# A change to a kernel

A Trainium2 kernel in Tile. Each change is traced through the code before it is run; then its result is given, and at the end why.

## The inputs

From the reference program:

~~~python
kernel_name = 'mk_adj_resnorm_d4_adj_512_a36b6e'
~~~

The reference program's inputs, by name, type and shape:

~~~text
x: float32 [2708, 512]
adj: float32 [2708, 2708]
L1_gnn_W_sa: float32 [512, 512]
L1_gnn_a_sa: float32 [1, 1024]
L1_gnn_W_gcnb: float32 [512, 512]
L1_gnn_b_gcnb: float32 [512]
L1_gnn_Wa: float32 [1, 1024]
L1_gnn_ba: float32 [1]
L1_gnn_Wb: float32 [1, 1024]
L1_gnn_bb: float32 [1]
L2_gnn_weight: float32 [4, 512, 512]
L3_gnn_W: float32 [512, 512]
L3_gnn_b: float32 [512]
~~~

## The kernel

This version passes the check below. Parts that the changes do not touch are left out, as marked.

~~~python
from contextlib import ExitStack
import concourse.bass as bass
import concourse.tile as tile
from concourse import mybir
from concourse._compat import with_exitstack
from concourse.masks import make_identity
F32 = mybir.dt.float32
BF = mybir.dt.bfloat16
AF = mybir.ActivationFunctionType
ALU = mybir.AluOpType
P = 128
EPS = 1e-5
NH = 1354
KT = 11
RANGES = [(0, 384), (384, 384), (768, 256), (1024, 330)]
RANGES0 = [(768, 256), (0, 384), (384, 384), (1024, 330)]
PLAIN = dict(P1=0, P7=1, P5=2, P6=3, P4=4, P3=5, P2=6)
FIRST = [("11", "B11", "a"), ("12", "B21", "a"), ("11", "B12", "b"), ("12", "B22", "b"),
# ... lines 19 to 29 stand in the diff
    nc = tc.nc
    N, D = x.shape
    NT = 2 * KT
    DC = D // P
    HD = D // 2
    assert N == 2 * NH and D == 512
    const = ctx.enter_context(tc.tile_pool(name="const", bufs=1))
    feat = ctx.enter_context(tc.tile_pool(name="feat", bufs=1))
    pool = ctx.enter_context(tc.tile_pool(name="pool", bufs=1))
    small = ctx.enter_context(tc.tile_pool(name="small", bufs=6))
    psum = ctx.enter_context(tc.tile_pool(name="psum", bufs=1, space=bass.MemoryType.PSUM))
    dram = ctx.enter_context(tc.tile_pool(name="dram", bufs=1, space=bass.MemoryType.DRAM))
    ident = const.tile([P, P], F32, name="ident")
# ... lines 43 to 54 left out
    gate = const.tile([P, NT, 2], F32, name="gate")
    rcol = const.tile([P, NT, 2], F32, name="rcol")
    rdeg = const.tile([P, NT], F32, name="rdeg")
    wab_sb = const.tile([P, 2 * DC, 2], F32, name="wab_sb")
# ... lines 59 to 73 stand in the diff
        return pool.tile([P, 384], F32, name=nm, tag="ring", bufs=RING)
    def tmp(nm):
        return pool.tile([P, 384], F32, name=nm, tag="tmp", bufs=NTMP)
    def trans(nm):
        return pool.tile([P, 384], F32, name=nm, tag="ring", bufs=RING)
    def nat(nm):
        return pool.tile([P, D], F32, name=nm, tag="nat", bufs=6)
    def mask_tile():
        return pool.tile([P, 384], BF, name="mask", tag="mask", bufs=6)
    def bank(nm, shape=None):
        return psum.tile(shape or [P, D], F32, name=nm, tag="x", bufs=8)
    events = []
# ... lines 86 to 136 stand in the diff
        q = x_source(src, k)[("B11", "B12", "B21", "B22").index(s)]
        t = b12_tile(k) if s == "B12" else new_x(s, k)
        eng.dma_start(out=t[:w], in_=q)
    def next_x(base, src, sums=0.95, halves=-0.25):
        q = nc.gpsimd
        for k in range(KT):
            f = k / KT
            if (k * P) < RANGES[-1][0]:
# ... lines 145 to 148 left out
                at(base - 0.85 + f, lambda k=k: x_load(src, k, "B21", q))
                at(base + 0.1 + f, lambda k=k: x_last(k))
            else:
                at(base + halves + 0.05 * (k - 8), lambda k=k: x_load(src, k, "B22", q))
# ... lines 153 to 173 stand in the diff
            pb = base + 7 * r - plain
            ph = PLAIN
            ks = range(nk)
            def load(ij, k, R0=R0, n=n, r=r, plain=plain):
                hi, hj = int(ij[0]) - 1, int(ij[1]) - 1
                w = wt(k)
# ... lines 180 to 196 stand in the diff
            def comb(dst, a, b, op, k, n=n, r=r, R0=R0):
                w = wt(k)
# ... lines 199 to 204 stand in the diff
            cw = {"s3": 0.3, "s1": 1.25, "s2": 2.1, "s4": 4.3}
            pw = {ij: (p + 0.3, f) for ij, (p, f) in when.items()}
            if plain:
                when = {"11": (-4.0, 0.2), "12": (-3.8, 0.2), "21": (-2.4, 0.4), "22": (-1.6, 0.4)}
                pw = {"11": (-0.9, 0.6), "12": (-0.3, 0.6), "21": (3.3, 0.9), "22": (4.1, 0.9)}
# ... lines 210 to 217 stand in the diff
                f = 0.75 * k / nk
                at(pb + cw["s3"] + f, lambda k=k, comb=comb: comb("s3", "11", "21", ALU.subtract, k))
                at(pb + cw["s1"] + f, lambda k=k, comb=comb: comb("21", "21", "22", ALU.add, k))
                at(pb + cw["s2"] + f, lambda k=k, comb=comb: comb("11", "21", "11", ALU.subtract, k))
                at(pb + cw["s4"] + f, lambda k=k, comb=comb: comb("11", "12", "11", ALU.subtract, k))
            B = {}
            def step(p, k, k0, k1, B=B, n=n, r=r):
                home, start = {"P1": ("u", 1), "P6": ("u", 0), "P7": ("c", 1), "P4": ("c", 0), "P5": ("d", 1),
                               "P3": ("d", 0), "P2": ("a", 1)}[p]
                w = wt(k)
                for c in range(2):
                    if k == k0 and start:
                        B[home, c] = bank("acc" + home)
                    nc.tensor.matmul(B[home, c][:, :n], X[STAT[p], k][:w, c * P : (c + 1) * P],
                                     A[r, MOV[p], k][:w, :n], start=bool(start and k == k0), stop=k == k1,
                                     skip_group_check=True)
            def plain_step(i, k, B=B, n=n, r=r):
                ij, st, home = FIRST[i]
# ... lines 236 to 241 left out
            if plain:
                for i in range(8):
                    for k in ks:
                        at(pb + i + k / nk, lambda i=i, k=k, step=plain_step: step(i, k))
            for p, i in ph.items() if not plain else ():
# ... lines 247 to 253 stand in the diff
                    at(pb + pos[k], lambda p=p, k=k, step=step, o=order: step(p, k, o[0], o[-1]))
            T = {}
            C = {}
# ... lines 257 to 260 left out
            def add(nm, t, other, h, e, T=T, B=B, C=C, n=n):
                for c in range(2):
                    o = B[other, c] if len(other) == 1 else T[other, c]
                    d = T[t, c] if nm == t else tmp(nm)
                    nc.vector.tensor_tensor(d[:, :n], T[t, c][:, :n], o[:, :n], ALU.add)
                    T[nm, c] = d
                    if h is not None:
                        C[h, 2 * e + c] = d
# ... lines 269 to 293 left out
    def layernorm(dsts, y, w, on_scalar=False):
        st = small.tile([P, 6], F32, name="st")
# ... lines 296 to 303 left out
        for d, c0, c1 in dsts:
# ... lines 305 to 308 left out
    def targets(t, direct, nm):
        if direct:
            k = t % KT
            return [(new_x("B11", k), 0, HD), (b12_tile(k), HD, D)]
        o = nat(nm)
        return [(o, 0, D)]
    def store(dst, dsts, w):
        for d, c0, c1 in dsts:
            nc.gpsimd.dma_start(out=dst[:, c0:c1], in_=d[:w])
    def cols(dsts, c):
        for d, c0, c1 in dsts:
            if c0 <= c * P < c1:
                return d[:, c * P - c0 : (c + 1) * P - c0]
    def untranspose(C, h, lo, w):
        ps = bank("ps_n")
        for c in range(DC):
            nc.tensor.transpose(ps[:w, c * P : (c + 1) * P], C[h, c][:, lo : lo + w], ident)
        return ps
    def transposed(dsts, w):
        ps = bank("ps_t", [P, DC, P])
        for c in range(DC):
            nc.tensor.transpose(ps[:, c, :w], cols(dsts, c)[:w], ident[:w, :w])
        t = pool.tile([P, DC, P], F32, name="xT", tag="xT", bufs=2)
        nc.scalar.copy(t[:, :, :w], ps[:, :, :w])
        return t
# ... lines 334 to 347 stand in the diff
    V = {}
    def tiles_of(R0, n):
# ... lines 350 to 356 stand in the diff
    def count_mask(R0, n, h, i, t=None, on_vector=False):
        w = wt(i % KT)
        t = cnt.pop((R0, h, i)) if t is None else t
# ... lines 360 to 374 left out
    def count_row(R0, n, h):
        ts = tiles_of(R0, n)
        r = small.tile([P, 2, 4], F32, name="r", bufs=2)
        ps = cnt.pop(h)
# ... lines 379 to 385 left out
    def spread_row(R0, n, h):
        r = cnt.pop((R0, h))
        pr = bank("pr")
        for j, q in enumerate(tiles_of(R0, n)):
# ... lines 390 to 400 stand in the diff
    def prep0(r, R0, n, h, hj, k, a):
        w = wt(k)
        t = trans("s")
        nc.vector.scalar_tensor_tensor(t[:w, :n], a[:w, :n], 0.0, row[R0, h][:w, :n], ALU.is_gt, ALU.mult)
        nc.vector.tensor_tensor(a[:w, :n], a[:w, :n], t[:w, :n], ALU.add)
    def run_sums(R0, n, h, after, quarters=True):
        ps = bank("rs", [P, 4])
# ... lines 408 to 411 left out
        ts = list(range(R0 // P, (R0 + n + P - 1) // P))
# ... lines 413 to 444 left out
    def done0(p0, dp, last, R0, n, h, C, tiles):
        for i, (t, lo, w) in enumerate(tiles):
            got = {}
            def a(t=t, got=got):
                got["x"] = fetch(X0[t])
            def b(t=t, lo=lo, w=w, got=got):
                ps = untranspose(C, h, lo, w)
                y = got["x"]
                nc.vector.scalar_tensor_tensor(y[:w], ps[:w], rd[t][:w], y[:w], ALU.mult, ALU.add)
                o = targets(t, last and not h, "o")
                layernorm(o, y, w, not last)
                store(X1[t], o, w)
            p = p0 + dp * i
# ... lines 458 to 464 stand in the diff
        for n in range(2):
            v = nat("va")
            nc.scalar.dma_start(out=v, in_=bcast(a_sa[:, n * D : (n + 1) * D], D))
            for c in range(DC):
                nc.vector.scalar_tensor_tensor(y, ws[c], 1.0, v, ALU.mult, ALU.mult,
# ... lines 470 to 484 stand in the diff
    for k in range(KT):
        f = k / KT
        at(-5.0 + f, lambda k=k: x0_load(k, "B11"))
        at(-4.5 + 0.3 * f, lambda k=k: x0_load(k, "B21"))
        at(-4.0 + 0.3 * f, lambda k=k: x0_load(k, "B12"))
        at(-3.0 + 0.3 * f, lambda k=k: x0_load(k, "B22"))
# ... lines 491 to 517 stand in the diff
            nc.vector.tensor_scalar(gate_x[:, q, j], sc[:, q, 2 + j], bab_sb[:, j : j + 1], None, ALU.add)
        s01 = small.tile([P, 4], F32, name="s01", bufs=2)
        nc.vector.tensor_scalar(s01[:, :m], sc[:, q, 0], 0.01, None, ALU.mult)
# ... lines 521 to 527 left out
    got1 = {}
    i = 0
    for R0, n in RANGES:
        for h in (1, 0):
# ... lines 532 to 541 stand in the diff
            h = int(ij[0]) - 1
# ... lines 543 to 549 stand in the diff
                nc.vector.scalar_tensor_tensor(d[:w, :n], a[:w, :n], 0.0, d[:w, :n], ALU.not_equal, ALU.add)
        for ij, p in (("11", -0.6), ("21", 0.05), ("22", 1.05), ("12", 3.6)):
            for k in range(KT):
                at(pb + p + 0.8 * k / KT, lambda ij=ij, k=k: tally(ij, k))
        def end(h):
            d = deg.pop((R0, h))
            ps = bank("ds", [P, 4])
            for i, q in enumerate(ts):
                wq = wt(q)
                nc.tensor.matmul(ps[:wq, i : i + 1], d[:, q * P - R0 : q * P - R0 + wq], ones_f, start=True, stop=True)
            for i, q in enumerate(ts):
                wq = wt(q)
# ... lines 562 to 568 stand in the diff
        for i, (t, lo, w) in enumerate(tiles):
            def b(t=t, lo=lo, w=w):
                pz = bank("pz", [P, 2])
                for c in range(DC):
                    nc.tensor.matmul(pz[:w], C[h, c][:, lo : lo + w], wab_sb[:, c, :], start=c == 0,
                                     stop=c == DC - 1)
                nc.vector.tensor_tensor(gate[:w, t, :], pz[:w], gate_x[:w, t, :], ALU.add)
                nc.scalar.activation(gate[:w, t, :], gate[:w, t, :], AF.Sigmoid)
                px = dense(lambda c: C[h, c][:, lo : lo + w], W[1], w)
                y = nat("y")
                nc.vector.tensor_tensor(y[:w], px[:w], vec[1][:w], ALU.add)
# ... lines 580 to 594 stand in the diff
        t = hj * KT + k
        e, f = trans("e"), trans("f")
        nc.scalar.activation(e[:w, :n], row[R0, h][0][:w, :n], AF.Exp, bias=neg_s[:w, t : t + 1])
        nc.scalar.activation(f[:w, :n], row[R0, h][1][:w, :n], AF.Exp, bias=neg_s01[:w, t : t + 1])
        nc.vector.tensor_tensor(e[:w, :n], e[:w, :n], f[:w, :n], ALU.min)
# ... lines 600 to 606 stand in the diff
            nc.vector.tensor_tensor(o, s, eps_col[:w, t : t + 1], ALU.add)
            nc.vector.reciprocal(o, o)
            nc.vector.tensor_tensor(o, o, gate[:w, t, 0:1], ALU.mult)
# ... lines 610 to 613 left out
    def done2(p0, dp, last, R0, n, h, C, tiles):
        gots = []
        for i, (t, lo, w) in enumerate(tiles):
            got = {}
            gots.append(got)
            def a(t=t, got=got):
                got["xb"] = fetch(XB[t])
            def b(t=t, lo=lo, w=w, got=got):
                px = dense(lambda c: C[h, c][:, lo : lo + w], W[2], w)
                y = got["xb"]
                nc.vector.scalar_tensor_tensor(y[:w], px[:w], rd[t][:w], y[:w], ALU.mult, ALU.add)
            def c(t=t, w=w, got=got):
                nc.scalar.activation(got["xb"][:w], got["xb"][:w], AF.Sigmoid)
            def d(t=t, w=w, got=got):
                got["x1"] = fetch(X1[t])
                y = got["x1"]
                nc.vector.tensor_tensor(y[:w], y[:w], got["xb"][:w], ALU.add)
                layernorm([(y, 0, D)], y, w)
# ... lines 632 to 645 stand in the diff
            q = p0 + g * m + 0.02 + 0.04 * i
            at(p - 0.3, a)
            at(p, b)
            at(q, c)
            at(q + 0.1, d)
# ... lines 651 to 729 stand in the diff
        if p < START:
            strict = len(nc.cur_bb.bb.instructions)
    last = {}
    for n, i in enumerate(list(nc.cur_bb.bb.instructions)[:3 * strict]):
        if i.engine in last:
            tc.add_manual_dep(i, last[i.engine].name,
# ... lines 736 to 739 left out
def kernel(x, adj, L1_gnn_W_sa, L1_gnn_a_sa, L1_gnn_W_gcnb, L1_gnn_b_gcnb, L1_gnn_Wa, L1_gnn_ba, L1_gnn_Wb,
# ... lines 741 to 761 left out
    for name, a in host.items():
        a = np.ascontiguousarray(a)
        arrays[f"in_{name}"] = a
        args.append(nc.dram_tensor(f"in_{name}", a.shape, mybir.dt.from_np(a.dtype), kind="ExternalInput").ap())
    args.append(nc.dram_tensor("out_0", host["x"].shape, F32, kind="ExternalOutput").ap())
# ... lines 767 to 770 left out
~~~

## The check

Each version is built for the chip and then run in the instruction-level simulator with its race detector on. The run must end, and the outputs must be finite and agree with the reference within bounds. A version can fail by a data race, a semaphore race, a deadlock, NaN or inf, wrong values, a read of memory that it has not written, or a refusal by the build. The simulator fills memory that was never written with NaN and refuses most reads of bytes that still belong to an earlier tile. Tile gives a tile its slot at its first write; tiles of one tag take their slots in the order in which the code first writes them, while other ready work may be reordered; a deadlock over slots is found when the kernel is built.

## Change 1, to the kernel above

~~~diff
--- before.py
+++ after.py
@@ -19,11 +19,18 @@
          ("21", "B11", "c"), ("22", "B21", "c"), ("21", "B12", "d"), ("22", "B22", "d")]
 STAT = dict(P1="B11", P7="T3", P5="T1", P6="T2", P2="B21", P4="T4", P3="B22")
 MOV = dict(P1="11", P7="s3", P5="21", P6="11", P2="12", P4="22", P3="11")
-RING = 42
+RING = 38
+NTMP = 17
+RANGES2 = [(0, 338), (676, 339)]
+ORDER2 = [["Q3", "Q2", "Q1", "Q6", "Q5", "Q7", "Q4"], ["Q1", "Q6", "Q7", "Q5", "Q4", "Q3", "Q2"]]
+OPS2 = dict(Q1=("11", "B11"), Q2=("12", "B21"), Q3=("s4", "B22"), Q4=("22", "T4"), Q5=("s1", "T1"),
+            Q6=("s2", "T2"), Q7=("s3", "T3"))
+K2 = 5
+SETS = ["B11", "B21", "B22", "T1", "T2", "T3", "T4"]
 START = 5.0
-NTMP = 9
 def wt(k):
     return min(P, NH - k * P) if k < KT else P
+HOME = [("A", 0), ("A", 1), ("A", 2), ("B", 0), ("B", 1), ("C", 0), ("C", 1), ("C", 2), ("D", 0), ("D", 1), ("R", 0)]
 @with_exitstack
 def gnn_kernel(ctx: ExitStack, tc: tile.TileContext, x, adjT, w_sa, a_sa, w_gcn, b_gcn, wab, bab, w_hop, w_out,
                b_out, out):
@@ -59,15 +66,24 @@
     bab_sb = const.tile([P, 2], F32, name="bab_sb")
     vmat = const.tile([P, DC, 4], F32, name="vmat")
     sc = const.tile([P, NT, 4], F32, name="sc")
-    nc.vector.memset(sc, 0.0)
+    sc2 = const.tile([P, NT, 2, 4], F32, name="sc2")
+    nc.vector.memset(sc2, 0.0)
     def feature(nm):
         return [dram.tile([wt(t % KT), D], F32, name=f"{nm}{t}", tag=f"{nm}{t}") for t in range(NT)]
     X1, XB, X2, Y0, Y1, Y2, X3 = (feature(nm) for nm in ("X1_", "XB_", "X2_", "Y0_", "Y1_", "Y2_", "X3_"))
     X0 = [x[h * NH + k * P : h * NH + k * P + wt(k), :] for h in range(2) for k in range(KT)]
     OUT = [out[h * NH + k * P : h * NH + k * P + wt(k), :] for h in range(2) for k in range(KT)]
-    X2T, X3T, SROW, DROW = ({(R0, h): dram.tile([c, w], F32, name=f"{nm}{R0}_{h}", tag=f"{nm}{R0}_{h}")
-                             for R0, w in RANGES for h in range(2)}
-                            for nm, c in (("X2T", D), ("X3T", D), ("SR", 2), ("DR", 1)))
+    SROW = {(R0, h): dram.tile([2, w], F32, name=f"SR{R0}_{h}", tag=f"SR{R0}_{h}")
+            for R0, w in RANGES for h in range(2)}
+    DROW = [dram.tile([1, NH], F32, name=f"DR{h}", tag=f"DR{h}") for h in range(2)]
+    X2T = {(g, h): dram.tile([D, 2 * n], F32, name=f"X2T{g}_{h}", tag=f"X2T{g}_{h}")
+           for g, (_, n) in enumerate(RANGES2) for h in range(2)}
+    X3T = {(g, h, s): dram.tile([D, n], F32, name=f"X3T{g}_{h}{s}", tag=f"X3T{g}_{h}{s}")
+           for g, (_, n) in enumerate(RANGES2) for h in range(2) for s in range(2)}
+    SUMS = ("s1", "s2", "s3", "s4")
+    SD = {m: dram.tile([NH, NH], F32, name=f"A{m}", tag=f"A{m}") for m in SUMS}
+    SE = {(m, g, s): dram.tile([HD, n], F32, name=f"E{m}{g}{s}", tag=f"E{m}{g}{s}")
+          for m in SUMS for g, (_, n) in enumerate(RANGES2) for s in range(2)}
     def bcast(src, n):
         return bass.AP(tensor=src.tensor, offset=src.offset, ap=[[0, P], [1, n]])
     def ring_tile(nm):
@@ -86,51 +102,46 @@
     def at(pos, fn):
         events.append((pos, len(events), fn))
     X = {}
-    def feat_tile(s, k):
-        if k < KT:
-            return feat.tile([P, HD], F32, name=f"{s}_{k}", tag=f"{s}_{k}")
-        return feat.tile([P, HD], F32, name=f"{s}_{k}", tag=f"e{k}_0")
-    EXT = {"T3": (1, 0), "T1": (1, 1), "T2": (2, 0), "B21": (2, 1), "T4": (3, 0), "B22": (3, 1)}
-    ext = {}
-    def ext_tile(s, k):
-        if s == "B11":
-            return feat.tile([P, HD], F32, name=f"eB{k}", tag=f"eB{k}")
-        i, half = EXT[s]
-        if (k, i) not in ext:
-            ext[k, i] = feat.tile([P, D], F32, name=f"e{k}_{i}", tag=f"e{k}_{i}")
-        return ext[k, i][:, half * HD : (half + 1) * HD]
-    def load_w(src, k):
+    groups = {}
+    def group(s, g):
+        shape = [P, HD] if g == "R" else [P, 3, HD]
+        groups[s, g] = (feat.tile(shape, F32, name=f"{s}{g}", tag=f"{s}{g}"), set())
+    def new_x(s, k):
+        X[s, k] = place(s, *HOME[k])
+        return X[s, k]
+    def place(s, g, i):
+        if (s, g) not in groups or i in groups[s, g][1]:
+            group(s, g)
+        t, used = groups[s, g]
+        used.add(i)
+        return t if g == "R" else t[:, i, :]
+    def spare_part(s, g):
+        return groups[s, g][0][:, 2, :]
+    def load_w(src):
         ts = []
         for c in range(DC):
-            t = feat.tile([P, D], F32, name=f"w{k}_{c}", tag=f"e{k}_{c}")
+            t = feat.tile([P, D], F32, name=f"w_{c}", tag=f"w_{c}")
             nc.scalar.dma_start(out=t, in_=src[c * P : (c + 1) * P, :])
             ts.append(t)
         return ts
-    def new_x(s, k):
-        X[s, k] = feat_tile(s, k) if k < KT else ext_tile(s, k)
-        return X[s, k]
     b12 = {}
     def x_sums(k):
         w = wt(k)
         b = b12.pop(k)
         b11, b22 = X["B11", k], X["B22", k]
-        for d, i, j in (("T1", b, b11), ("T2", b22, "T1"), ("T3", b22, b)):
-            j = X[j, k] if isinstance(j, str) else j
-            o = b if d == "T3" and ("B12", k) in X else new_x(d, k)
-            nc.vector.tensor_tensor(o[:w], i[:w], j[:w], ALU.subtract)
+        nc.vector.tensor_tensor(new_x("T1", k)[:w], b[:w], b11[:w], ALU.subtract)
+        nc.vector.tensor_tensor(new_x("T2", k)[:w], b22[:w], X["T1", k][:w], ALU.subtract)
+        X["T3", k] = b
+        nc.vector.tensor_tensor(b[:w], b22[:w], b[:w], ALU.subtract)
         X.pop(("B12", k), None)
     def x_last(k):
         w = wt(k)
         nc.vector.tensor_tensor(new_x("T4", k)[:w], X["B21", k][:w], X["T2", k][:w], ALU.subtract)
     def b12_tile(k):
-        b12[k] = pool.tile([P, HD], F32, name="b12", tag="b12", bufs=4)
+        b12[k] = place("T3", *HOME[k])
         return b12[k]
     def x_source(src, k):
-        if k < KT:
-            lo, hi = src[k], src[KT + k]
-        else:
-            e = (k - KT) * P
-            lo, hi = src[0][e : e + P, :], src[0][HD + e : HD + e + P, :]
+        lo, hi = src[k], src[KT + k]
         return lo[:, :HD], lo[:, HD:], hi[:, :HD], hi[:, HD:]
     def x_load(src, k, s, eng):
         w = wt(k)
@@ -153,21 +164,43 @@
                 at(base + max(halves, 0.1) + 0.05 * (k - 8), lambda k=k: x_load(src, k, "B21", q))
                 at(base + sums + 0.03 * (k - 8), lambda k=k: x_sums(k))
                 at(base + sums + 0.4 + 0.03 * (k - 8), lambda k=k: x_last(k))
-    def next_ext(base, src):
-        for k in (KT, KT + 1):
-            def go(k=k):
-                ext.clear() if k == KT else None
-                for s in ("B11",):
-                    x_load([src], k, s, nc.scalar)
-            at(base + 0.2, go)
-            def rest(k=k):
-                for s in ("B22", "B12", "B21"):
-                    x_load([src], k, s, nc.scalar)
-                x_sums(k)
-                x_last(k)
-            at(base + 1.05 + 0.2 * (k - KT), rest)
-    def sweep(base, nk, ranges, prep=None, extra=None, done=None, evac=None, ext_src=None, lead=0.0, first=False,
-              late=None, sums=False):
+    def next_x2(base, src, ext_src=None, one=False):
+        q = nc.gpsimd
+        m = RANGES2[1][0] // P
+        early = {"B11": (-5.8, m), "B12": (-4.8, m)}
+        if one:
+            early["B22"] = (-0.95, RANGES[-1][0] // P)
+        def go(s, ks, ext):
+            for k in ks:
+                x_load(src, k, s, q)
+            if ext and ext_src is not None:
+                c0 = HD if s in ("B12", "B22") else 0
+                for i, g in enumerate("BD"):
+                    r0 = (HD if s in ("B21", "B22") else 0) + i * P
+                    t = place("T3" if s == "B12" else s, g, 2)
+                    nc.scalar.dma_start(out=t, in_=ext_src[r0 : r0 + P, c0 : c0 + HD])
+        for s, p in (("B22", 0.0 if one else -1.95), ("B21", 0.02), ("B11", 1.6), ("B12", 1.8)):
+            ks = list(range(KT))
+            if s in early:
+                lo, m = early[s]
+                at(base + lo, lambda s=s, m=m: go(s, range(m), True))
+                ks = range(m, KT)
+            at(base + p, lambda s=s, ks=ks: go(s, ks, ks[0] == 0))
+        def sums(g):
+            i = slice(0, 2 if g in "BD" and ext_src is None else 3)
+            part = lambda t: t[: wt(KT - 1)] if g == "R" else t[:, i, :]
+            for s in ("T1", "T2", "T4"):
+                group(s, g)
+            t = {s: part(groups[s, g][0]) for s in SETS}
+            nc.vector.tensor_tensor(t["T1"], t["T3"], t["B11"], ALU.subtract)
+            nc.vector.tensor_tensor(t["T2"], t["B22"], t["T1"], ALU.subtract)
+            nc.vector.tensor_tensor(t["T3"], t["B22"], t["T3"], ALU.subtract)
+            nc.vector.tensor_tensor(t["T4"], t["B21"], t["T2"], ALU.subtract)
+            for s in ("T1", "T2", "T3", "T4"):
+                groups[s, g][1].update(range(3))
+        for i, g in enumerate("ACBDR"):
+            at(base + 3.2 + 0.5 * i, lambda g=g: sums(g))
+    def sweep(base, nk, ranges, prep=None, extra=None, done=None, first=False, late=None, sums=False, save=False):
         A, spare = {}, {}
         for r, (R0, n) in enumerate(ranges):
             plain = first and r == 0
@@ -180,17 +213,12 @@
                 if plain and ij == "22" and k >= KT - 8:
                     i = k - (KT - 8)
                     if i % 2 == 0:
-                        spare[i // 2] = feat.tile([P, D], F32, name="aw", tag=f"e{KT + 1}_{i // 2}")
+                        spare[i // 2] = feat.tile([P, D], F32, name="aw", tag=f"w_{i // 2}")
                     t = spare[i // 2][:, i % 2 * HD : i % 2 * HD + n]
                 else:
                     t = ring_tile("a" + ij)
-                if k < KT:
-                    j0 = hj * NH + k * P
-                    src = adjT[j0 : j0 + w, hi * NH + R0 : hi * NH + R0 + n]
-                else:
-                    e = hj * HD + (k - KT) * P
-                    src = ext_src[R0, hi][e : e + P, :]
-                nc.sync.dma_start(out=t[:w, :n], in_=src)
+                j0 = hj * NH + k * P
+                nc.sync.dma_start(out=t[:w, :n], in_=adjT[j0 : j0 + w, hi * NH + R0 : hi * NH + R0 + n])
                 A[r, ij, k] = t
             def prepare(ij, k, r=r, R0=R0, n=n):
                 prep(r, R0, n, int(ij[0]) - 1, int(ij[1]) - 1, k, A[r, ij, k])
@@ -199,6 +227,9 @@
                 if dst == "s3":
                     A[r, "s3", k] = ring_tile("s3")
                 nc.vector.tensor_tensor(A[r, dst, k][:w, :n], A[r, a, k][:w, :n], A[r, b, k][:w, :n], op)
+                if save:
+                    m = dst if dst == "s3" else {("21", "21"): "s1", ("11", "21"): "s2", ("11", "12"): "s4"}[dst, a]
+                    nc.gpsimd.dma_start(out=SD[m][k * P : k * P + w, R0 : R0 + n], in_=A[r, dst, k][:w, :n])
                 if sums and (dst, a) in (("21", "21"), ("11", "12")):
                     add_run(R0, int(dst == "21"), n, w, A[r, dst, k])
             when = {"11": (-1.0, 1.0), "21": (-0.4, 1.0), "22": (0.75, 0.8), "12": (3.2, 1.0)}
@@ -210,8 +241,8 @@
             for ij in ("11", "21", "22", "12"):
                 for k in ks:
                     p, f = when[ij]
-                    at(pb + p - lead + f * k / nk, lambda ij=ij, k=k, load=load: load(ij, k))
-                    if prep is not None and k < KT:
+                    at(pb + p + f * k / nk, lambda ij=ij, k=k, load=load: load(ij, k))
+                    if prep is not None:
                         p, f = pw[ij]
                         at(pb + p + f * k / nk, lambda ij=ij, k=k, prepare=prepare: prepare(ij, k))
             for k in ks if not plain else ():
@@ -247,7 +278,7 @@
                 order = list(ks)
                 pos = {k: i + k / nk for k in ks}
                 if p == "P1" and r == 0 and late is not None:
-                    order = [k for k in ks if not 8 <= k < KT] + [8, 9, 10]
+                    order = list(range(8)) + [8, 9, 10]
                     pos.update({k: i + j / nk for j, k in enumerate(order)})
                     pos.update({k: i + late + 0.05 * (k - 8) for k in (8, 9, 10)})
                 for k in ks:
@@ -334,14 +365,17 @@
     def dense(lhs, wts, w):
         ps = bank("ps_d")
         for c in range(DC):
-            nc.tensor.matmul(ps[:w], lhs(c), wts[c], start=c == 0, stop=c == DC - 1)
+            for n in range(len(wts) // DC):
+                r = wts[c] if len(wts) == DC else wts[2 * c + n]
+                o = ps[:w] if len(wts) == DC else ps[:w, n * HD : (n + 1) * HD]
+                nc.tensor.matmul(o, lhs(c), r, start=c == 0 and n == 0, stop=c == DC - 1, skip_group_check=True)
         return ps
     def fetch(src, nm="ld"):
         t = nat(nm)
         nc.sync.dma_start(out=t[: src.shape[0]], in_=src)
         return t
-    def store_T(dst, xT, lo, w):
-        nc.gpsimd.dma_start(out=dst[:, lo : lo + w].rearrange("(c p) i -> p c i", p=P), in_=xT[:, :, :w])
+    def store_T(dst, xT):
+        nc.gpsimd.dma_start(out=dst.rearrange("(c p) i -> p c i", p=P), in_=xT)
     S = [28.0 * s for s in range(8)]
     row, run, rd = {}, {}, {}
     cnt = {}
@@ -350,7 +384,7 @@
         return list(range(R0 // P, (R0 + n + P - 1) // P))
     def count_load(R0, n, h, i):
         w = wt(i % KT)
-        t = pool.tile([P, 384], F32, name="cl", tag="cl", bufs=4)
+        t = tmp("cl")
         j0 = (i // KT) * NH + (i % KT) * P
         nc.gpsimd.dma_start(out=t[:w, :n], in_=adjT[j0 : j0 + w, h * NH + R0 : h * NH + R0 + n])
         cnt[R0, h, i] = t
@@ -390,11 +424,11 @@
             w = wt(q)
             nc.tensor.transpose(pr[:, q * P - R0 : q * P - R0 + w], r[:w, 1, j : j + 1].to_broadcast([w, P]),
                                 ident[:w, :w])
-        row[R0, h] = ring_tile("row")
+        row[R0, h] = tmp("row")
         nc.scalar.copy(row[R0, h][:, :n], pr[:, :n])
     def add_run(R0, h, n, w, t):
         if (R0, h) not in run:
-            run[R0, h] = ring_tile("run")
+            run[R0, h] = tmp("run")
             nc.vector.tensor_copy(run[R0, h][:, :n], t[:, :n])
         else:
             nc.vector.tensor_tensor(run[R0, h][:w, :n], run[R0, h][:w, :n], t[:w, :n], ALU.add)
@@ -458,7 +492,7 @@
             at(p - 0.3, a)
             at(p, b)
     def start0():
-        ws = load_w(w_sa, KT)
+        ws = load_w(w_sa)
         nc.scalar.dma_start(out=wab_sb, in_=wab)
         nc.scalar.dma_start(out=bab_sb, in_=bcast(bab, 2))
         y = nat("vy")
@@ -470,15 +504,9 @@
                                                accum_out=vmat[:, c, n : n + 1])
         for c in range(DC):
             nc.vector.tensor_copy(vmat[:, c, 2:4], wab_sb[:, DC + c, :])
-    def spread_v(j):
-        ps = bank("pv")
-        for c in range(DC):
-            nc.tensor.transpose(ps[:, c * P : (c + 1) * P], vmat[:, c, j : j + 1].to_broadcast([P, P]), ident)
-        V[j] = feat.tile([P, D], F32, name=f"V{j}", tag=f"e{KT + 1}_{j}")
-        nc.scalar.copy(V[j], ps)
     def x0_load(k, s):
         if s == "B12":
-            X["B12", k] = b12[k] = X["T3", k] = feat_tile("T3", k)
+            X["B12", k] = b12_tile(k)
             nc.sync.dma_start(out=b12[k][: wt(k)], in_=x_source(X0, k)[1])
         else:
             x_load(X0, k, s, nc.scalar if s == "B11" else nc.sync)
@@ -491,27 +519,37 @@
         at(6.2 + 0.9 * f, lambda k=k: x_sums(k))
         at(7.5 + f, lambda k=k: x_last(k))
     at(9.3, start0)
-    for j in range(4):
-        at(11.2 + 0.4 * j, lambda j=j: spread_v(j))
     sweep(S[0], KT, RANGES0, prep=prep0, extra=extra0, done=done0, first=True, sums=True)
     next_x(S[1], X1)
     W = {}
     vec = {}
     def start1():
-        W[1] = load_w(w_gcn, KT)
+        W[1] = load_w(w_gcn)
         vec[1] = const.tile([P, D], F32, name="vec", tag="vec")
         nc.scalar.dma_start(out=vec[1], in_=bcast(b_gcn, D))
     at(S[1] - 1.0, start1)
     deg = {}
+    def spread_v():
+        homes = [spare_part(s, "B") for s in SETS] + [spare_part("B22", "D")]
+        for j in range(4):
+            ps = bank("pv")
+            for c in range(DC):
+                nc.tensor.transpose(ps[:, c * P : (c + 1) * P], vmat[:, c, j : j + 1].to_broadcast([P, P]), ident)
+            for e in range(2):
+                V[j, e] = homes[2 * j + e]
+                nc.scalar.copy(V[j, e], ps[:, e * HD : (e + 1) * HD])
+    at(S[1] + 0.5, spread_v)
     def score(t, w, got):
         x1 = got[t]
         junk = nat("vy")
         for j in range(4):
-            nc.vector.scalar_tensor_tensor(junk[:w], x1[:w], 1.0, V[j][:w], ALU.mult, ALU.mult,
-                                           accum_out=sc[:w, t, j : j + 1])
+            for e in range(2):
+                nc.vector.scalar_tensor_tensor(junk[:w, :HD], x1[:w, e * HD : (e + 1) * HD], 1.0, V[j, e][:w],
+                                               ALU.mult, ALU.mult, accum_out=sc2[:w, t, e, j : j + 1])
     def scores_end(R0, h, ts):
         q = slice(h * KT + ts[0], h * KT + ts[-1] + 1)
         m = len(ts)
+        nc.vector.tensor_tensor(sc[:, q, :], sc2[:, q, 0, :], sc2[:, q, 1, :], ALU.add)
         nc.vector.tensor_scalar(neg_s[:, q], sc[:, q, 1], -1.0, None, ALU.mult)
         nc.vector.tensor_scalar(neg_s01[:, q], sc[:, q, 1], -0.01, None, ALU.mult)
         for j in range(2):
@@ -532,10 +570,10 @@
             for k in tiles_of(R0, n):
                 def go(t=h * KT + k):
                     got1[t] = fetch(X1[t])
-                at(S[1] + 0.2 + i, go)
-                at(S[1] + 0.6 + i, lambda t=h * KT + k, w=wt(k): score(t, w, got1))
+                at(S[1] + 0.7 + 0.95 * i, go)
+                at(S[1] + 1.1 + 0.95 * i, lambda t=h * KT + k, w=wt(k): score(t, w, got1))
                 i += 1
-            at(S[1] + 0.62 + i - 1, lambda R0=R0, h=h, ts=tiles_of(R0, n): scores_end(R0, h, ts))
+            at(S[1] + 1.12 + 0.95 * (i - 1), lambda R0=R0, h=h, ts=tiles_of(R0, n): scores_end(R0, h, ts))
     def extra1(pb, r, R0, n, A):
         ts = tiles_of(R0, n)
         def tally(ij, k):
@@ -543,7 +581,7 @@
             w = wt(k)
             a = A[r, ij, k]
             if (R0, h) not in deg:
-                deg[R0, h] = d = ring_tile("deg")
+                deg[R0, h] = d = tmp("deg")
                 nc.vector.tensor_scalar(d[:w, :n], a[:w, :n], 0.0, None, ALU.not_equal)
             else:
                 d = deg[R0, h]
@@ -562,7 +600,7 @@
                 o = rdeg[:wq, h * KT + q : h * KT + q + 1]
                 nc.vector.tensor_scalar(o, ps[:wq, i : i + 1], 1.0, None, ALU.max)
                 nc.vector.reciprocal(o, o)
-                nc.gpsimd.dma_start(out=DROW[R0, h][0:1, q * P - R0 : q * P - R0 + wq].rearrange("a i -> i a"), in_=o)
+                nc.gpsimd.dma_start(out=DROW[h][0:1, q * P : q * P + wq].rearrange("a i -> i a"), in_=o)
         at(pb + 2.6, lambda: end(1))
         at(pb + 5.2, lambda: end(0))
     def done1(p0, dp, last, R0, n, h, C, tiles):
@@ -580,15 +618,17 @@
                 nc.scalar.mul(y[:w], y[:w], gate[:w, t, 1:2])
                 nc.gpsimd.dma_start(out=XB[t], in_=y[:w])
             at(p0 + dp * i, b)
-    sweep(S[1], KT, RANGES, extra=extra1, done=done1, late=0.85)
+    sweep(S[1], KT, RANGES, extra=extra1, done=done1, late=0.85, save=True)
     eps_col = const.tile([P, NT], F32, name="eps_col")
     def start2():
-        W[2] = load_w(w_sa, KT + 1)
         nc.scalar.activation(eps_col, g_col, AF.Exp)
         nc.vector.tensor_scalar(eps_col, eps_col, 1e-5, None, ALU.mult)
     at(S[2] - 1.9, start2)
     def start2b():
-        W[3] = load_w(w_hop[3], KT)
+        W[3] = load_w(w_hop[3])
+        W[2] = [spare_part(s, g) for s in ("T1", "T2", "T3", "T4") for g in "BD"]
+        for i, t in enumerate(W[2]):
+            nc.scalar.dma_start(out=t, in_=w_sa[i // 2 * P : (i // 2 + 1) * P, i % 2 * HD : (i % 2 + 1) * HD])
     at(S[2] + 2.5, start2b)
     def prep2(r, R0, n, h, hj, k, a):
         w = wt(k)
@@ -600,7 +640,7 @@
         nc.vector.scalar_tensor_tensor(a[:w, :n], a[:w, :n], 0.0, e[:w, :n], ALU.not_equal, ALU.mult)
     def extra2(pb, r, R0, n, A):
         def rows(h):
-            row[R0, h] = [ring_tile("row") for _ in range(2)]
+            row[R0, h] = [tmp("row") for _ in range(2)]
             for m in range(2):
                 nc.sync.dma_start(out=row[R0, h][m][:, :n], in_=bcast(SROW[R0, h][m : m + 1, :], n))
         def share(o, s, t, w):
@@ -632,14 +672,16 @@
                 nc.gpsimd.dma_start(out=X2[t], in_=y[:w])
             def e(lo=lo, w=w, got=got):
                 xT = transposed([(got["x1"], 0, D)], w)
-                store_T(X2T[R0, h], xT, lo, w)
+                for g, (i0, m) in enumerate(RANGES2):
+                    c0, c1 = max(R0 + lo, i0), min(R0 + lo + w, i0 + 2 * m)
+                    if c0 < c1:
+                        store_T(X2T[g, h][:, c0 - i0 : c1 - i0], xT[:, :, c0 - R0 - lo : c1 - R0 - lo])
                 got["xT"] = xT
             def f(t=t, w=w, got=got):
                 ps = dense(lambda c: got["xT"][:, c, :w], W[3], w)
-                o = targets(t, last and not h, "y0")
-                for tl, c0, c1 in o:
-                    nc.scalar.copy(tl[:w], ps[:w, c0:c1])
-                store(Y0[t], o, w)
+                o = nat("y0")
+                nc.scalar.copy(o[:w], ps[:w])
+                nc.gpsimd.dma_start(out=Y0[t], in_=o[:w])
             m = len(tiles)
             g = min(dp, 0.28)
             p = p0 + g * i
@@ -651,79 +693,226 @@
             at(q + 0.32 + 0.6 * dp * i, e)
             at(q + 0.5 + 0.6 * dp * i, f)
     sweep(S[2], KT, RANGES, prep=prep2, extra=extra2, done=done2, sums=True)
+    def split(h, r0, w):
+        out = []
+        r = r0
+        while r < r0 + w:
+            k = r // P
+            m = min(r0 + w, (k + 1) * P) - r
+            out.append((h * KT + k, r - k * P, r - r0, m))
+            r += m
+        return out
+    def store2(dst, o, h, r0, w):
+        for t, a, b, m in split(h, r0, w):
+            nc.gpsimd.dma_start(out=dst[t][a : a + m, :], in_=o[b : b + m, :])
+    def fetch2(src, h, r0, w):
+        o = nat("ld")
+        for t, a, b, m in split(h, r0, w):
+            nc.sync.dma_start(out=o[b : b + m, :], in_=src[t][a : a + m, :])
+        return o
+    def ext_sums(g):
+        n = RANGES2[g][1]
+        for s in range(2):
+            for q in range(2):
+                E = {}
+                for ij in ("11", "21", "22", "12"):
+                    E[ij] = ring_tile("a" + ij)
+                    e = (int(ij[1]) - 1) * HD + q * P
+                    nc.sync.dma_start(out=E[ij][:, :n], in_=X2T[g, int(ij[0]) - 1][e : e + P, s * n : (s + 1) * n])
+                E["s3"] = ring_tile("s3")
+                for m, o, a, b, op in (("s3", "s3", "11", "21", ALU.subtract), ("s1", "21", "21", "22", ALU.add),
+                                       ("s2", "11", "21", "11", ALU.subtract), ("s4", "12", "12", "11", ALU.subtract)):
+                    nc.vector.tensor_tensor(E[o][:, :n], E[a][:, :n], E[b][:, :n], op)
+                    nc.gpsimd.dma_start(out=SE[m, g, s][q * P : (q + 1) * P, :], in_=E[o][:, :n])
+    def sweep2(base, ext, done, extra=None):
+        nk = K2 + ext
+        u = 2 / 7
+        for g, (i0, n) in enumerate(RANGES2):
+            Q, C = {}, {}
+            for j, m in enumerate(ORDER2[g]):
+                b = base + 14 * g + 2 * j
+                op, st = OPS2[m]
+                Z, T, B = {}, {}, {}
+                def load(p, q, k, op=op, Z=Z, g=g, i0=i0, n=n):
+                    Z[p, q, k] = t = ring_tile("z")
+                    hi, hj = (None, None) if op[0] == "s" else (int(op[0]) - 1, int(op[1]) - 1)
+                    w = wt(KT - 1) if q == 2 else P
+                    if k < K2:
+                        r0, c0 = (q * K2 + k) * P, i0 + p * n
+                        src = SD[op] if hi is None else adjT[hj * NH : (hj + 1) * NH, hi * NH : (hi + 1) * NH]
+                        src = src[r0 : r0 + w, c0 : c0 + n]
+                    elif hi is None:
+                        src = SE[op, g, p][q * P : (q + 1) * P, :]
+                    else:
+                        src = X2T[g, hi][hj * HD + q * P : hj * HD + (q + 1) * P, p * n : (p + 1) * n]
+                    nc.sync.dma_start(out=t[:w, :n], in_=src)
+                for p, q, pos, f in ((0, 0, -3.0, 1.0), (1, 0, -2.5, 1.0), (1, 1, -1.3, 0.9), (0, 1, 1.6, 0.9)):
+                    for k in range(nk):
+                        at(b + u * (pos + f * k / nk), lambda p=p, q=q, k=k, f=load: f(p, q, k))
+                for p in (1, 0):
+                    at(b + u * (2.6 - 0.1 * p), lambda p=p, f=load: f(p, 2, 0))
+                def comb(o, x, y, op, k, Z=Z, n=n):
+                    if o == "s3":
+                        Z["s3", k] = ring_tile("s3")
+                    d = Z["s3", k] if o == "s3" else Z[o + (k,)]
+                    nc.vector.tensor_tensor(d[:, :n], Z[x + (k,)][:, :n], Z[y + (k,)][:, :n], op)
+                for o, x, y, op_, pos in (("s3", (0, 0), (1, 0), ALU.subtract, -0.5), ((1, 0), (1, 0), (1, 1), ALU.add, 0.6),
+                                          ((0, 0), (1, 0), (0, 0), ALU.subtract, 1.5),
+                                          ((0, 0), (0, 1), (0, 0), ALU.subtract, 4.05)):
+                    for k in range(nk):
+                        at(b + u * (pos + 0.8 * k / nk), lambda a=(o, x, y, op_, k), f=comb: f(*a))
+                def tsum(nm, x, y, T=T, st=st, nk=nk):
+                    for i in range(2):
+                        kk = min(3, nk - 3 * i)
+                        def get(v):
+                            if v[0] == "t":
+                                return T[v, i].rearrange("p (k d) -> p k d", d=P)[:, :kk, :]
+                            t = groups[st, "ABCD"[2 * (int(v[1]) - 1) + i]][0]
+                            c = int(v[2]) - 1
+                            return t[:, :kk, c * P : (c + 1) * P]
+                        T[nm, i] = ring_tile("t")
+                        nc.vector.tensor_tensor(get(nm), get(x), get(y), ALU.subtract)
+                for nm, x, y, pos in (("t3", "b22", "b12", -0.9), ("t1", "b12", "b11", 0.1), ("t2", "b22", "t1", 0.9),
+                                      ("t4", "b21", "t2", 1.9)):
+                    if g == j == 0:
+                        pos = max(pos, 0.4)
+                    at(b + u * pos, lambda a=(nm, x, y), f=tsum: f(*a))
+                def stat(v, k, T=T, st=st):
+                    i, kk = k // 3, k % 3
+                    if v[0] == "t":
+                        return T[v, i][:, kk * P : (kk + 1) * P]
+                    c = int(v[2]) - 1
+                    return groups[st, "ABCD"[2 * (int(v[1]) - 1) + i]][0][:, kk, c * P : (c + 1) * P]
+                def step(i, v, z, home, start, k, B=B, Z=Z, stat=stat, n=n, nk=nk):
+                    if start and k == 0:
+                        B[home] = bank("acc" + home)
+                    a = Z["s3", k] if z == "s3" else Z[z + (k,)]
+                    nc.tensor.matmul(B[home][:, :n], stat(v, k), a[:, :n], start=bool(start and k == 0),
+                                     stop=k == nk - 1, skip_group_check=True)
+                def rest(home, p, c, B=B, Z=Z, st=st, n=n):
+                    w = wt(KT - 1)
+                    nc.tensor.matmul(B[home][:, :n], groups[st, "R"][0][:w, c * P : (c + 1) * P], Z[p, 2, 0][:w, :n],
+                                     start=False, stop=True, skip_group_check=True)
+                for i, (v, z, home, start) in enumerate((
+                        ("b11", (0, 0), "u", 1), ("t3", "s3", "c", 1), ("t1", (1, 0), "d", 1), ("t2", (0, 0), "u", 0),
+                        ("t4", (1, 1), "c", 0), ("b22", (0, 0), "d", 0), ("b21", (0, 1), "a", 1))):
+                    for k in range(nk):
+                        at(b + u * (i + k / nk), lambda a=(i, v, z, home, start, k), f=step: f(*a))
+                for home, p, c, pos in (("c", 1, 0, 4.5), ("u", 1, 1, 4.7), ("d", 0, 1, 5.5), ("a", 0, 0, 6.5)):
+                    at(b + u * pos, lambda a=(home, p, c), f=rest: f(*a))
+                src, dst = {(0, "Q6"): ("Q1", "Q1"), (0, "Q4"): ("Q1", "Q1"), (1, "Q6"): ("Q1", "U"), (1, "Q7"): ("U", "V"),
+                            (1, "Q4"): ("V", "V"), (1, "Q3"): ("U", "U"), (1, "Q2"): ("Q1", "Q1")}.get((g, m), (None, m))
+                def leave(p, c, home, first, B=B, Q=Q, src=src, dst=dst, n=n):
+                    if not first:
+                        s_, d = Q[dst, p, c], Q[dst, p, c]
+                    elif src is None:
+                        Q[dst, p, c] = tmp("q")
+                        nc.scalar.copy(Q[dst, p, c][:, :n], B[home][:, :n])
+                        return
+                    else:
+                        s_ = Q[src, p, c]
+                        d = s_ if dst == src else tmp("q")
+                        Q[dst, p, c] = d
+                    nc.vector.tensor_tensor(d[:, :n], s_[:, :n], B[home][:, :n], ALU.add)
+                for p, c, home, first, pos in ((0, 0, "u", 1, 1.02), (1, 1, "c", 1, 2.02), (1, 1, "d", 0, 3.02),
+                                               (1, 0, "u", 1, 4.02), (0, 1, "u", 1, 4.03), (1, 1, "u", 0, 4.9),
+                                               (1, 0, "c", 0, 5.02), (0, 1, "d", 0, 6.02), (0, 0, "a", 0, 7.02)):
+                    at(b + u * pos, lambda a=(p, c, home, first), f=leave: f(*a))
+                after = {(0, "Q1"): [("Q2", "Q1")], (0, "Q5"): [("Q5", "Q1"), ("Q3", "Q5")],
+                         (0, "Q7"): [("Q5", "Q7"), ("Q1", "Q7")],
+                         (1, "Q5"): [("U", "Q5"), ("Q5", "V")]}.get((g, m), [])
+                def add(x, y, p, c, Q=Q, n=n):
+                    nc.vector.tensor_tensor(Q[x, p, c][:, :n], Q[x, p, c][:, :n], Q[y, p, c][:, :n], ALU.add)
+                for p, c, pos in ((1, 1, 5.1), (1, 0, 5.2), (0, 1, 6.2), (0, 0, 7.1)):
+                    for i, (x, y) in enumerate(after):
+                        at(b + u * (pos + 0.05 * i), lambda a=(x, y, p, c), f=add: f(*a))
+                fin = {(0, "Q5"): (0, "Q2", "Q3"), (0, "Q4"): (1, "Q1", "Q5"), (1, "Q4"): (1, "V", "Q5"),
+                       (1, "Q2"): (0, "Q1", "U")}.get((g, m))
+                if fin is not None:
+                    h, lo_, hi_ = fin
+                    def cc(s, c, Q=Q, lo_=lo_, hi_=hi_):
+                        return Q[hi_ if c >= 2 else lo_, s, c % 2]
+                    tiles = [(s, lo, min(P, n - lo)) for s in range(2) for lo in range(0, n, P)]
+                    done(b + 2.1, 0.15 if (g, h) != (1, 0) else 0.12, g, i0, n, h, cc, tiles)
+            if extra is not None:
+                extra(base + 14 * g, g, i0, n)
+    def untranspose2(cc, s, lo, w):
+        ps = bank("ps_n")
+        for c in range(DC):
+            nc.tensor.transpose(ps[:w, c * P : (c + 1) * P], cc(s, c)[:, lo : lo + w], ident)
+        return ps
+    at(S[2] + 20.0, lambda: ext_sums(0))
+    at(S[3] + 5.0, lambda: ext_sums(1))
     def hop_done(dst):
-        def done(p0, dp, last, R0, n, h, C, tiles):
-            for i, (t, lo, w) in enumerate(tiles):
-                def b(t=t, lo=lo, w=w):
-                    ps = untranspose(C, h, lo, w)
-                    o = targets(t, last and not h, "y")
-                    for tl, c0, c1 in o:
-                        nc.scalar.copy(tl[:w], ps[:w, c0:c1])
-                    store(dst[t], o, w)
+        def done(p0, dp, g, i0, n, h, cc, tiles):
+            for i, (s, lo, w) in enumerate(tiles):
+                def b(s=s, lo=lo, w=w):
+                    ps = untranspose2(cc, s, lo, w)
+                    o = nat("y")
+                    nc.scalar.copy(o[:w], ps[:w])
+                    store2(dst, o, h, i0 + s * n + lo, w)
                 at(p0 + dp * i, b)
         return done
-    def done5(p0, dp, last, R0, n, h, C, tiles):
-        for i, (t, lo, w) in enumerate(tiles):
+    def done5(p0, dp, g, i0, n, h, cc, tiles):
+        for i, (s, lo, w) in enumerate(tiles):
             got = {}
-            def a(t=t, got=got):
-                got["x"] = fetch(X2[t])
-            def b(t=t, lo=lo, w=w, got=got):
-                ps = untranspose(C, h, lo, w)
+            r0 = i0 + s * n + lo
+            def a(r0=r0, w=w, got=got):
+                got["x"] = fetch2(X2, h, r0, w)
+            def b(s=s, lo=lo, w=w, r0=r0, got=got):
+                ps = untranspose2(cc, s, lo, w)
                 y = got["x"]
                 nc.vector.tensor_tensor(y[:w], ps[:w], y[:w], ALU.add)
-                o = targets(t, last and not h, "o")
-                layernorm(o, y, w)
-                store(X3[t], o, w)
+                o = nat("o")
+                layernorm([(o, 0, D)], y, w, True)
+                store2(X3, o, h, r0, w)
                 got["o"] = o
-            def c(lo=lo, w=w, got=got):
-                store_T(X3T[R0, h], transposed(got["o"], w), lo, w)
+            def c(s=s, lo=lo, w=w, got=got):
+                store_T(X3T[g, h, s][:, lo : lo + w], transposed([(got["o"], 0, D)], w)[:, :, :w])
             p = p0 + dp * i
             at(p - 0.3, a)
             at(p, b)
             at(p + 0.5, c)
     for s, hop, src, done in ((3, 2, Y0, hop_done(Y1)), (4, 1, Y1, hop_done(Y2)), (5, 0, Y2, done5)):
-        next_x(S[s], src, *((1.3, 0.3) if s == 3 else (0.95, -0.25)))
-        next_ext(S[s], w_hop[hop])
-        sweep(S[s], KT + 2, RANGES, done=done, ext_src=X2T, late=1.4 if s == 3 else 0.85)
-    next_x(S[6], X3)
+        next_x2(S[s], src, w_hop[hop], s == 3)
+        sweep2(S[s], 1, done)
+    next_x2(S[6], X3)
     def start6():
-        W[6] = load_w(w_out, KT)
+        W[6] = load_w(w_out)
         vec[6] = const.tile([P, D], F32, name="vec", tag="vec")
         nc.scalar.dma_start(out=vec[6], in_=bcast(b_out, D))
     at(S[6] + 2.0, start6)
-    def extra6(pb, r, R0, n, A):
-        def rows(h):
-            row[R0, h] = ring_tile("row")
-            nc.sync.dma_start(out=row[R0, h][:, :n], in_=bcast(DROW[R0, h], n))
-        for h in range(2):
-            at(pb + 3.0, lambda h=h: rows(h))
-    def done6(p0, dp, last, R0, n, h, C, tiles):
-        def pre(c):
-            t = trans("x3T")
-            nc.sync.dma_start(out=t[:, :n], in_=X3T[R0, h][c * P : (c + 1) * P, :])
-            y = C[h, c]
+    def done6(p0, dp, g, i0, n, h, cc, tiles):
+        def rows(s):
+            row[g, h, s] = ring_tile("row")
+            nc.sync.dma_start(out=row[g, h, s][:, :n], in_=bcast(DROW[h][0:1, i0 + s * n : i0 + (s + 1) * n], n))
+        def pre(s, c):
+            t = ring_tile("x3T")
+            nc.sync.dma_start(out=t[:, :n], in_=X3T[g, h, s][c * P : (c + 1) * P, :])
+            y = cc(s, c)
             nc.vector.tensor_tensor(y[:, :n], y[:, :n], t[:, :n], ALU.add)
-            nc.vector.tensor_tensor(y[:, :n], y[:, :n], row[R0, h][:, :n], ALU.mult)
+            nc.vector.tensor_tensor(y[:, :n], y[:, :n], row[g, h, s][:, :n], ALU.mult)
             nc.vector.tensor_tensor(y[:, :n], y[:, :n], t[:, :n], ALU.add)
-        order = (2, 3, 0, 1)
-        early = {(1, 2): -0.95, (1, 3): -0.9, (0, 2): -1.05, (0, 3): -1.0}
-        for j, c in enumerate(order):
-            at(p0 + early.get((h, c), 0.01 * j), lambda c=c: pre(c))
-        for i, (t, lo, w) in enumerate(tiles):
+        for s in range(2):
+            at(p0 - 0.6, lambda s=s: rows(s))
+            for c in range(DC):
+                at(p0 + 0.4 * s + 0.05 * c, lambda s=s, c=c: pre(s, c))
+        for i, (s, lo, w) in enumerate(tiles):
             got = {}
-            def a(t=t, got=got):
-                got["x"] = fetch(X3[t])
-            def b(t=t, lo=lo, w=w, got=got):
-                px = dense(lambda c: C[h, c][:, lo : lo + w], W[6], w)
+            r0 = i0 + s * n + lo
+            def a(r0=r0, w=w, got=got):
+                got["x"] = fetch2(X3, h, r0, w)
+            def b(s=s, lo=lo, w=w, r0=r0, got=got):
+                px = dense(lambda c: cc(s, c)[:, lo : lo + w], W[6], w)
                 y = nat("y")
                 nc.vector.tensor_tensor(y[:w], px[:w], vec[6][:w], ALU.add)
                 nc.vector.scalar_tensor_tensor(y[:w], y[:w], 0.0, got["x"][:w], ALU.max, ALU.add)
-                layernorm([(y, 0, D)], y, w)
-                nc.sync.dma_start(out=OUT[t], in_=y[:w])
-            p = p0 + 0.2 + dp * i
+                layernorm([(y, 0, D)], y, w, True)
+                nc.sync.dma_start(out=out[h * NH + r0 : h * NH + r0 + w, :], in_=y[:w])
+            p = p0 + 0.4 + (0.25 if dp > 0.13 else 0.15) * i
             at(p - 0.3, a)
             at(p, b)
-    sweep(S[6], KT, RANGES, extra=extra6, done=done6, late=0.85)
+    sweep2(S[6], 0, done6)
     strict = 0
     for p, _, fn in sorted(events, key=lambda e: e[:2]):
         fn()
~~~

### Trace

1. The hunks, in order.
- Constants: `RING` 42 to 38, `NTMP` 9 to 17, new `RANGES2`, `ORDER2`, `OPS2`, `K2`, `SETS`, `HOME`.
- `sc2` takes over the memset of `sc`; DRAM tiles `X2T`, `X3T`, `DROW`, `SD`, `SE` get new shapes.
- Feature tiles become groups: one `[P, 3, HD]` tile per (set, A..D), `[P, HD]` for R, handed out by `place`. `load_w` uses tags `w_0..w_3`.
- `x_sums` and `b12_tile` now put B12 and T3 in one tile, `x_source` loses its extension path; `next_ext` is replaced by `next_x2`.
- `sweep` loses `ext_src` and `lead`, and gains `save` to `SD`. `cl`, `run`, `deg` and the `row` tiles of `spread_row` and `extra2` move to tag `tmp`.
- `dense` takes eight half-width weights. `spread_v` and `W[2]` live in spare parts of groups.
- Sweeps 3 to 6 become `ext_sums`, `sweep2`, new `hop_done`, `done5`, `done6`.

2. Space per partition. Before: features 7·11·1024 = 78848, extensions 8·2048 + 2·1024 = 18432, `b12` 4096; sum 101376. After: 7·(4·3072 + 1024) = 93184 plus `w_` 8192 = 101376. Ring and tmp: 51·1536 + `cl` 6144 = 84480 before, 55·1536 = 84480 after. Only `sc2` (22·2·4·4 = 704 bytes) is added. The total with the left-out constants cannot be formed; growth is under 1 KiB.

3. `dense` with eight weights: the first matmul has `start` on columns 0..255, and the second (c=0, n=1) has none on columns 256..511. The Trainium skill's PSUM page says a `first_mm` matmul clears the written-bits of the whole 2 KiB bank on the quadrants written, so the second overwrites. Both write `ps[:w]`, the same quadrants. Sound.

4. Scores: `sc2` is zeroed everywhere, `score` fills `[:w, t, e, j]`, and `scores_end` adds both halves into `sc[:, q, :]` on all 128 partitions before any read of `sc`. Removing the old memset leaves no hole.

5. `spread_v` at S[1]+0.5 takes `spare_part(s, "B")`. For T4, `x_last(3)` runs at S[1]+0.1+3/11 = +0.37, so the new B group exists. B22 group D comes at -0.25. The last score is at 1.1 + 0.95·21 = 21.05 after S[1]. Both `homes` lists fit.

6. Group renewal while older parts are still read: `x_load` B21 for k=0 is at S[1]-0.85, and P2 for k=2 at S[1]-1+2/11 = -0.82. The new tile is named before the old tile's last read, but `X["B21", 2]` still points to the old one and that matmul needs nothing from the new tile. The load merely waits for the release; no cycle is visible.

7. Ring occupancy in `sweep2`, nk = 6, in units of u from b. At 0.3: z(0,0), z(1,0), z(1,1), s3 at 6 each, t3 and t1 at 2 each, 28 in all. At 2.6: three z sets of 6, what is left of z(1,0), two rest tiles and t1, t2, t4, about 29. Next loads start at 4, when z(1,0), s3, t3 and t1 are finished. This stays below 38.

8. tmp in `sweep2`, g=0: Q3, Q2, Q1, Q5 hold 16 of 17. Q7 needs its second tile at b+2u+0.02u = 0.58 after its own b, which is 2.58 on Q5's scale. Output tiles for s=0 run at 2.1, 2.25, 2.4 and end the use of Q2/Q3 s=0, four slots. No cycle appears.

9. `next_x2` at S[3]. `m = RANGES2[1][0] // P` = 676 // 128 = 5. For B11: `at(base + lo, ... go(s, range(m), True))` at S[3]-5.8, so k = 0..4, whose homes are A0, A1, A2, B0, B1. Then `for i, g in enumerate("BD")` calls `place("B11", "B", 2)` and `place("B11", "D", 2)`. Which tile does the second return?

10. `place` makes a new group only `if (s, g) not in groups or i in groups[s, g][1]`. Group D of B11 was last renewed for S[1] by parts 0 and 1 (k = 8, 9 via `targets`), so its used set is {0, 1}. `spare_part` adds nothing to it, and no printed line loads features for S[2]. Part 2 is absent from {0, 1}, so the extension rows go into the old D tile.

11. Later, at S[3]+1.6, `go("B11", range(5, 11), ks[0] == 0)` passes False for `ext`. At k=8, `place("B11", "D", 0)` finds 0 in {0, 1, 2} and calls `group`, creating a new D tile. Its parts 0 and 1 are loaded; part 2 is not, since the extension DMA is not repeated.

12. Does another line write part 2 of this new tile? `sums("D")` renews only T1, T2, T4, and `W[2]` and `spread_v` used earlier groups. No writer exists before `sums("D")`.

13. Who reads it? `sums("D")` at S[3]+3.2+0.5·3 has `i = slice(0, 3)` because `ext_src` is given, and computes `t["T1"] = t["T3"] - t["B11"]` over all three parts. That reads part 2 of the new B11 D tile. With one buffer per tag the slot is the same, so those bytes belong to the earlier tile, and the simulator refuses such a read.

14. T3 suffers likewise: B12 early at S[3]-4.8 with m=5 writes `place("T3", "D", 2)` in the old tile, then k=8 at +1.8 makes a new one. B22 early has m=8 (k 0..7, groups A to C), also leaving D old until k=8. Only B21, whose `ks` starts at 0 and covers 8 and 9 first, is right.

15. A second harm: the old T3 D part 2 holds `W[2][5]`. The write is emitted at S[3]-4.8, but `done2` of the last range reads `W[2]` after that range's matmuls, near S[3]. Those reads get hop weights instead of `w_sa`, giving wrong values in X2. This shows only if the run reaches its end.

16. Weighing: the build shows no cycle or illegal operand in the printed lines. The read in step 13 happens on every schedule, since no instruction writes that part of the new tile before it. It stops the run before outputs are compared, so it ranks above the wrong values of step 15. The forecast is a refused read of bytes never written in the new D group tiles.

Verdict before the run: it reads memory that it has not written, or goes out of bounds (chance of passing: 5 in 100).

### Result

The version read memory that it had not written, or went out of bounds.

~~~text
RuntimeError: Attempt to read data for sbuf tensor B22D_10384 (id: 2123) accessed memory that's potentially conflicting with
  - B22D_4235 (line 108, id: 948)
~~~

## Trying a fix

Step 14 found this for B22 early: the reading tile is B22D_10384 (id 2123), the earlier tile B22D_4235 (line 108, id 948). Each D extension load must follow the loads of parts 0 and 1; B11 and T3 need the same cure, which also removes step 15's overwrite.

~~~diff
--- before.py
+++ after.py
@@ -171,10 +171,12 @@
         if one:
             early["B22"] = (-0.95, RANGES[-1][0] // P)
-        def go(s, ks, ext):
+        def go(s, ks):
             for k in ks:
                 x_load(src, k, s, q)
-            if ext and ext_src is not None:
+            if ext_src is not None:
                 c0 = HD if s in ("B12", "B22") else 0
                 for i, g in enumerate("BD"):
+                    if K2 * (i + 1) - 1 not in ks:
+                        continue
                     r0 = (HD if s in ("B21", "B22") else 0) + i * P
                     t = place("T3" if s == "B12" else s, g, 2)
@@ -184,7 +186,7 @@
             if s in early:
                 lo, m = early[s]
-                at(base + lo, lambda s=s, m=m: go(s, range(m), True))
+                at(base + lo, lambda s=s, m=m: go(s, range(m)))
                 ks = range(m, KT)
-            at(base + p, lambda s=s, ks=ks: go(s, ks, ks[0] == 0))
+            at(base + p, lambda s=s, ks=ks: go(s, ks))
         def sums(g):
             i = slice(0, 2 if g in "BD" and ext_src is None else 3)
~~~

Index 4 now triggers B's extension rows and index 9 D's, each after its group's parts 0 and 1, so all three parts share one tile. New D tiles open no earlier than before and no space is added, so a new slot cycle is unlikely. The D rows arrive later, but before their readers. The main risk is a hidden fault, for instance B22 at S[3]+0.0 reading Y0 before the left-out timing writes it. Chance of passing: 77 in 100.

The patched version passed the check.

The run confirms that the build and the simulator's checks accept the patch; it was not run on a chip. The patch cures the fault: each extension row lands in the tile that index 4 or 9 fills, in sweeps 3 to 5. It gives up the early D extension loads of B11 and T3 and, in sweep 3, of B22. "must follow" is too strong: opening the new group before the early load should also do.

## Why change 1 failed

The rule comes from the check's text: the simulator refuses most reads of bytes that still belong to an earlier tile. Before the change, the extension rows shared no tile with the features' rows: B11's had tag `eB{k}`, B12's tag `b12`, and B21's and B22's lay in halves of tiles `e{k}_{i}`, made anew after `ext.clear()`. With one slot per tag in `feat`, B22's rows would sit at the same bytes, but the write over `W[2][5]` would give a chip wrong X2 (not run).

The trace in hindsight. Steps 9 to 12 decided it, on B11's D group; step 14 carried the mechanism to B22. These steps hold. Step 16 has the read of step 13, on B11's D tile, stop the run, but the message names B22's. The trace named only `sums("D")`, at S[3]+4.7, as a reader; `tsum` of Q3, first in `ORDER2[0]`, reads all three parts of B22's D group near S[3]+0.114, and is likely the read that stopped it.

The build completes, so the slot doubts of steps 6 to 8 ended in no deadlock found. The output times of step 8 are those of sweeps 3 to 5; in sweep 6 `done6` puts the same tiles at 2.5, 2.75 and 3.0. Step 1 says that `SD` and `SE` get new shapes, but they are new tiles. Step 15's overwrite of `W[2][5]` is not shown by the run. The patched version lacks it, because T3's D extension rows now load after k = 8 has opened the new tile. When `done2` reads `W[2]` rests on left-out lines, and step 2's total on left-out constants.

To carry over. When parts of one tile are handed out by a used set and loads are split into early and late batches, check that the early batch's extra part goes to the tile that the late batch fills, not to the previous one.
